# A change to a kernel

A Trainium2 kernel in raw Bass. Each change is traced through the code before it is run; then its result is given, and at the end why.

## The inputs

The reference program's inputs, by name, type and shape:

~~~text
x: float32 [32, 128, 128]
itok_B_34_63: int32 [32]
fside_Bx16xSxS_0: float32 [32, 16, 128, 128]
itok_B_6_14: int32 [32]
mask_Bx1xSxS_bk0: bool [32, 1, 128, 128]
L0_cond_W_ada: float32 [128, 256]
L0_cond_b_ada: float32 [256]
L0_cond_Wq: float32 [128, 128]
L0_cond_bq: float32 [128]
L0_cond_Wk: float32 [128, 128]
L0_cond_bk: float32 [128]
L0_cond_Wv: float32 [128, 128]
L0_cond_bv: float32 [128]
L0_cond_Wo: float32 [128, 128]
L0_cond_bo: float32 [128]
L0_cond_W1: float32 [128, 512]
L0_cond_b1: float32 [512]
L0_cond_W2: float32 [512, 128]
L0_cond_b2: float32 [128]
L0_cond_g2: float32 [128]
L0_cond_beta2: float32 [128]
L1_cond_ln_g: float32 [128]
L1_cond_ln_b: float32 [128]
L1_cond_subj_emb: float32 [32, 64]
L1_cond_hyp_w1: float32 [64, 128]
L1_cond_hyp_b1: float32 [128]
L1_cond_hyp_w2: float32 [128, 128]
L1_cond_hyp_b2: float32 [128]
L1_cond_sty_w1: float32 [128, 64]
L1_cond_sty_b1: float32 [64]
L1_cond_sty_w2: float32 [64, 256]
L1_cond_sty_b2: float32 [256]
L1_cond_router_w: float32 [128, 8]
L1_cond_exp_w1: float32 [8, 128, 512]
L1_cond_exp_b1: float32 [8, 512]
L1_cond_exp_w2: float32 [8, 512, 128]
L1_cond_exp_b2: float32 [8, 128]
~~~

## The kernel

This version passes the check below. Parts that the changes do not touch are left out, as marked.

~~~python
from contextlib import ExitStack
import numpy as np
import concourse.bass as bass
from concourse import mybir
ALU = mybir.AluOpType
ACT = mybir.ActivationFunctionType
AX = mybir.AxisListType
F32 = mybir.dt.float32
BF16 = mybir.dt.bfloat16
I32 = mybir.dt.int32
U32 = mybir.dt.uint32
U8 = mybir.dt.uint8
P = 128
NB = 32
H, HD = 16, 8
FF = 512
NCH = FF // P
E = 8
# ... lines 19 to 21 left out
K_PART = [0, 1, 2, 0, 1, 2, 0, 1]
BK = 64 + NCH
# ... lines 24 to 29 stand in the diff
REGION = TOKENS + P
MAX_TILES = TOPK * TOKENS // P + E - 1
# ... lines 32 to 37 stand in the diff
        self.count = count or (NB if unit == 4 else NB // 2)
    @property
    def v(self):
        return self.i * self.unit + self.c
    def ring(self, r):
        return self.c % r
    def turn(self, r):
        return self.i * (self.unit // r) + self.c // r
    def __bool__(self):
        return not isinstance(self.i, int) or 0 <= self.v < self.count
# ... lines 48 to 56 left out
def wait(eng, sem, value):
    if not isinstance(value, int) or value > 0:
        eng.wait_ge(sem, value)
def wait_first(eng, *options):
    for exists, sem, value in options:
        if exists:
            wait(eng, sem, value)
            return
def settle(eng, n):
# ... lines 66 to 74 stand in the diff
    for s in range(4 * LOOP_TO, LAST_SLOT + 1):
        slot(Slot(s // 4, s % 4))
def all_tiles(eng, slot):
    for s in range(0, 8):
        slot(Slot(s // 4, s % 4))
    with eng.Fori(2, TILES // 4) as i:
        for b in range(4):
            slot(Slot(i, b))
    for s in range(TILES, TILES + 4):
        slot(Slot(s // 4, s % 4))
def build(nc, a, out, phases=3):
    ctx = ExitStack()
    with ctx:
        def sb(name, shape, dt=F32):
            return ctx.enter_context(nc.sbuf_tensor(name, shape, dt))
        def sem(name):
            return ctx.enter_context(nc.semaphore(name))
# ... lines 92 to 96 left out
        before = sb("before", [P, P], BF16)
        ones_b = sb("ones_b", [P, P], BF16)
        m_half = sb("m_half", [P, 4])
# ... lines 100 to 126 stand in the diff
        gamma = sb("gamma", [P, NB, 2])
        beta = sb("beta", [P, NB])
        w_e1 = sb("w_e1", [P, E, FF])
        w_e2 = sb("w_e2", [P, E, NCH, P])
        resid = sb("resid", [P, NB, P])
        b_e1 = sb("b_e1", [P, E, NCH])
# ... lines 133 to 148 left out
        x_in = sb("x_in", [P, 2, 2, P])
# ... lines 150 to 152 left out
        x_t = sb("x_t", [P, 2, 2 * P])
# ... lines 154 to 158 left out
        v_pad = sb("v_pad", [P, 4, 2, 8, VW])
# ... lines 160 to 165 left out
        ctx_t = sb("ctx_t", [P, P])
        x_2b = sb("x_2b", [P, P])
        n_2 = sb("n_2", [P, P])
        h_2 = sb("h_2", [P, P])
# ... lines 170 to 173 left out
        h_f = sb("h_f", [P, P])
# ... lines 175 to 192 left out
        slot_i = sb("slot_i", [P, 2, TOPK], I32)
        def res(n):
            return resid[:, bass.ds(n.v, 1), :].rearrange("p o d -> p (o d)")
# ... lines 196 to 198 left out
        t_ps = [bank("t_ps0"), bank("t_ps1")]
        c_ps = bank("c_ps")
        m0, m1, m2 = bank("m0"), bank("m1"), bank("m2")
# ... lines 202 to 208 stand in the diff
        parts_stored = sem("parts_stored")
        stack_loaded = [sem(f"stack_loaded{r}") for r in range(2)]
        (p_xt, p_xb, p_qk, p_v, p_s, p_t, p_pv, p_den, p_ct, p_wo, p_n2, p_up, p_dn, p_zt, p_rr, p_pos) = (
            sem(n) for n in ("p_xt", "p_xb", "p_qk", "p_v", "p_s", "p_t", "p_pv", "p_den", "p_ct", "p_wo", "p_n2",
                             "p_up", "p_dn", "p_zt", "p_rr", "p_pos"))
        (a_xt, a_qk, a_exp, a_c, a_ct, a_h2, a_tanh, a_ht, a_rr, a_gate, a_hf, a_mask,
         a_part) = (
            sem(n) for n in ("a_xt", "a_qk", "a_exp", "a_c", "a_ct", "a_h2", "a_tanh", "a_ht", "a_rr", "a_gate", "a_hf",
                             "a_mask", "a_part"))
        (v_statf, v_xn, v_xb, v_v, v_part, v_s, v_ctx, v_x2, v_n2, v_u, v_gelu, v_x3, v_z, v_statt,
         v_hf, v_route, v_pos) = (
            sem(n) for n in ("v_statf", "v_xn", "v_xb", "v_v", "v_part", "v_s", "v_ctx", "v_x2", "v_n2",
                             "v_u", "v_gelu", "v_x3", "v_z", "v_statt", "v_hf", "v_route", "v_pos"))
        v_gates = sem("v_gates")
        v_mv, v_posc, v_hf3, v_rt = sem("v_mv"), sem("v_posc"), sem("v_hf3"), sem("v_rt")
        (g_rf, g_r2, g_r3, g_rt, g_sub, g_b2) = (sem(n) for n in ("g_rf", "g_r2", "g_r3", "g_rt", "g_sub", "g_b2"))
        g_rows = [sem(f"g_rows{r}") for r in range(2)]
        z_rows, t_tab, mp_tab = sem("z_rows"), sem("t_tab"), sem("mp_tab")
        b1_ready = sem("b1_ready")
        B1_STEPS = 14
        TAB_STEPS = 27
        rows_loaded = [sem(f"rows_loaded{r}") for r in range(4)]
        (mp_t, mp_up, mp_dn, ma_ht, ma_relu, ma_y, mv_meta, mv_w, mv_u, mv_y) = (
            sem(n) for n in ("mp_t", "mp_up", "mp_dn", "ma_ht", "ma_relu", "ma_y", "mv_meta", "mv_w", "mv_u", "mv_y"))
# ... lines 233 to 266 stand in the diff
                sp.dma_start(x_in[:, j.ring(2)], a["x"][bass.ds(j.v * 2, 2)].rearrange("b t d -> t b d")).then_inc(
                    x_loaded[j.ring(2)], 16)
            def load_mask(j):
                wait(sp, a_mask, j.v - 1)
                settle(sp, j)
                sp.dma_start(mask_u8[:, j.ring(2)], a["mask"][bass.ds(j.v * 2, 2)].rearrange("b q k -> q b k")).then_inc(
# ... lines 273 to 289 left out
            def load_stack(j):
# ... lines 291 to 296 left out
                for hh in range(2):
                    for s0, n_sl in ((0, 3), (3, 3), (6, 2)):
                        rows = slice(64 * hh + HD * s0, 64 * hh + HD * (s0 + n_sl))
                        q_src = bass.AP(tensor=part_scr.tensor, offset=base + Q_PART[s0] * PART + hh * 64 * 2 * P,
                                        ap=[[0, n_sl], [8 * 2 * P, HD], [1, 8 * 2 * P]])
                        k_src = bass.AP(tensor=part_scr.tensor, offset=base + 3 * PART + hh * 64 * 2 * P,
# ... lines 303 to 310 stand in the diff
                sp.dma_start(b_e1[:], a["exp_b1"]).then_inc(e_loaded, 16)
                sp.dma_start(b_e2[:], a["exp_b2"].rearrange("(o e) n -> o e n", o=1).broadcast_to((P, E, P))).then_inc(e_loaded, 16)
            def slot(s):
                if isinstance(s.i, int) and 4 * s.i + s.b == 2:
                    load_experts()
                if s.odd and s.pair(5 + 2):
                    j = s.pair(5 + 2)
                    if not isinstance(j.v, int) or j.v >= 2:
                        load_x(j)
# ... lines 320 to 359 left out
        def _(pool):
# ... lines 361 to 387 left out
            def sub(n, half):
                pool.wait_ge(v_s, 4 * n.v + 2 * half + 2)
                h0 = 8 * half
                sl = score[:, n.ring(4), h0:h0 + 8, :]
                nc.gpsimd.tensor_tensor(sl, sl, top[:, n.ring(2), h0:h0 + 8].unsqueeze(2).broadcast_to((P, 8, P)),
                                        ALU.subtract).then_inc(g_sub, 1)
            def slot(s):
# ... lines 395 to 398 left out
                                            ALU.pow).then_inc(g_r2, 1)
                if s.batch(1):
# ... lines 401 to 407 stand in the diff
                    nc.gpsimd.tensor_tensor(rs_3[:, n.ring(2):n.ring(2) + 1], mv_3[:, n.ring(2), 1:2], m_half[:, 0:1],
                                            ALU.pow).then_inc(g_r3, 1)
# ... lines 410 to 451 left out
        def _(act):
            def once(ins):
                ins.then_inc(pre_act, 1)
            act.wait_ge(pre_dve, 9)
            once(nc.scalar.activation(pre[:, 5], pre[:, 4], ACT.Sin))
            act.wait_ge(pre_act, 1)
# ... lines 458 to 475 stand in the diff
                nc.scalar.activation(prob[:, c % 2], t_ps[c % 2][:, :], ACT.Exp).then_inc(a_exp, 1)
            def slot(s):
                n = s.batch(6)
                if n:
                    act.wait_ge(p_rr, n.v + 1)
                    wait(act, g_rows[n.ring(2)], 32 * n.turn(2))
                    nc.scalar.activation(row[:, n.ring(2), :, 0:P + E],
                                         m0[:, 0:P + E].unsqueeze(1).broadcast_to((P, TOPK, P + E)),
# ... lines 484 to 493 left out
                if n:
                    act.wait_ge(p_n2, n.v + 1)
                    wait(act, p_up, n.v)
                    nc.scalar.activation(h_2[:], m2[:, 0:P], ACT.Identity, bias=cols[:, C_BETA2:C_BETA2 + 1],
                                         scale=cols[:, C_G2:C_G2 + 1]).then_inc(a_h2, 1)
                if not s.odd and s.pair(4):
# ... lines 500 to 502 left out
                    act.wait_ge(pre_act, 3)
                    act.wait_ge(pre_dve, 10)
                    for b in range(2):
                        nc.scalar.activation(x_t[:, j.ring(2), b * P:(b + 1) * P], m0[:, b * P:(b + 1) * P],
                                             ACT.Identity, bias=shift[:, bass.ds(j.v * 2 + b, 1)],
                                             scale=scale1[:, bass.ds(j.v * 2 + b, 1)]).then_inc(a_xt, 1)
# ... lines 509 to 515 stand in the diff
                    nc.scalar.activation(qk_f[:, 2 * P:4 * P], m0[:, 2 * P:4 * P], ACT.Identity,
                                         bias=cols[:, C_BK:C_BK + 1]).then_inc(a_qk, 1)
# ... lines 518 to 523 left out
                if n:
                    act.wait_ge(p_ct, n.v + 1)
                    wait(act, p_wo, n.v)
                    nc.scalar.activation(ctx_t[:], m1[:, 0:P], ACT.Copy).then_inc(a_ct, 1)
# ... lines 528 to 542 left out
                if n:
                    act.wait_ge(p_zt, n.v + 1)
                    nc.scalar.activation(h_t[:, n.ring(2)], m0[:, 0:P], ACT.Identity, bias=cols[:, C_LNB:C_LNB + 1],
                                         scale=cols[:, C_LNG:C_LNG + 1]).then_inc(a_ht, 1)
# ... lines 547 to 550 left out
                if s.odd and s.pair(1):
                    j = s.pair(1)
                    act.wait_ge(mask_loaded[j.ring(2)], 16 * (j.turn(2) + 1))
                    wait(act, p_s, 8 * (j.v - 1))
                    nc.scalar.activation(mask_b[:, j.ring(2)], mask_u8[:, j.ring(2)], ACT.Copy,
# ... lines 556 to 562 stand in the diff
                if n:
                    act.wait_ge(mp_t, n.v + 1)
                    wait(act, mp_up, n.v - 1)
                    nc.scalar.activation(h_mt[:, n.ring(2)], t_ps[n.ring(2)][:, 0:P], ACT.Copy).then_inc(ma_ht, 1)
                n = s.tile(1)
                if n:
                    act.wait_ge(mv_u, n.v + 1)
                    nc.scalar.activation(hid[:, n.ring(2)], hid[:, n.ring(2)], ACT.Relu).then_inc(ma_relu, 1)
# ... lines 571 to 578 left out
        def _(dve):
            seen = [0]
            def once(ins):
# ... lines 582 to 594 stand in the diff
                settle(dve, j)
                for b in range(2):
                    nc.vector.bn_stats(stat_f[:, b], x_in[:, r, b]).then_inc(v_statf, 1)
# ... lines 598 to 602 left out
                wait(dve, g_rf, j.v - 1)
                nc.vector.tensor_scalar(mv_f[:, r, :, 1], mv_f[:, r, :, 1], EPS, None, ALU.add).then_inc(v_statf, 2)
# ... lines 605 to 611 stand in the diff
            c1 = 6.28125
            c2 = float(np.float32(np.floor((two_pi - c1) * 2 ** 20) / 2 ** 20))
            c3 = float(np.float32(two_pi - c1 - c2))
            magic = 1.5 * 2 ** 23
            once(nc.vector.tensor_scalar(pre[:, 2], pre[:, 1], 1.0 / two_pi, cols[:, C_PHASE:C_PHASE + 1],
                                         ALU.mult, ALU.add))
            once(nc.vector.tensor_scalar(pre[:, 2], pre[:, 2], magic, magic, ALU.add, ALU.subtract))
            once(nc.vector.scalar_tensor_tensor(pre[:, 3], pre[:, 2], -c1, pre[:, 1], ALU.mult, ALU.add))
            once(nc.vector.scalar_tensor_tensor(pre[:, 4], pre[:, 2], -c2, pre[:, 3], ALU.mult, ALU.add))
            once(nc.vector.scalar_tensor_tensor(pre[:, 3], pre[:, 2], -c3, pre[:, 4], ALU.mult, ALU.add))
# ... lines 622 to 651 stand in the diff
                wait(dve, p_xt, j.v)
                for b in range(2):
                    nc.vector.tensor_scalar(x_n[:, b], x_in[:, r, b], mv_f[:, r, b, 0:1], rs_f[:, r, b:b + 1],
                                            ALU.subtract, ALU.mult).then_inc(v_xn, 1)
            def scores(n, c):
# ... lines 657 to 661 left out
                for k in range(4):
                    h = 4 * c + k
                    ins = nc.vector.tensor_tensor_reduce(
# ... lines 665 to 667 left out
            def stats(n, src, st, mv, eps, s_, k):
                settle(dve, n)
                nc.vector.bn_stats(st[:], src).then_inc(s_, 1)
# ... lines 671 to 674 left out
                nc.vector.tensor_scalar(mv[:, n.ring(2), 1:2], mv[:, n.ring(2), 1:2], eps, None,
                                        ALU.add).then_inc(s_, 1)
            norm_f(At(2, 0, 0))
            made = [0]
            def make(ins):
# ... lines 680 to 698 stand in the diff
                n = s.batch(3)
                if n:
                    dve.wait_ge(g_r2, n.v + 1)
                    wait(dve, p_n2, n.v)
                    nc.vector.tensor_scalar(n_2[:], res(n), mv_2[:, n.ring(2), 0:1],
                                            rs_2[:, n.ring(2):n.ring(2) + 1], ALU.subtract, ALU.mult).then_inc(v_n2, 1)
                n = s.batch(4)
                if n:
                    dve.wait_ge(p_dn, n.v + 1)
                    dve.wait_ge(g_b2, n.v + 1)
# ... lines 709 to 745 left out
                if n:
                    r = n.ring(2)
                    dve.wait_ge(g_rt, n.v + 1)
                    b_n = beta[:, bass.ds(n.v, 1)]
                    wait(dve, a_hf, n.v)
                    nc.vector.tensor_tensor(coef[:, 0:2], gamma[:, bass.ds(n.v, 1), :].rearrange("p o k -> p (o k)"),
                                            rs_t[:, r:r + 1].broadcast_to((P, 2)), ALU.mult).then_inc(v_hf3, 1)
                    dve.wait_ge(v_hf3, n.v + 1)
                    nc.vector.scalar_tensor_tensor(coef[:, 2:3], mv_t[:, r, 0:1], coef[:, 1:2], b_n,
                                                   ALU.mult, ALU.add).then_inc(v_hf, 1)
                if not s.odd and s.pair(4):
                    j = s.pair(4)
# ... lines 758 to 764 stand in the diff
                    for b in range(2):
                        r = (2 * j.c + b) % 4
                        wait(dve, p_pv, 4 * (j.v * 2 + b - 3))
# ... lines 768 to 774 stand in the diff
                n = s.batch(4)
                if n:
                    dve.wait_ge(g_r3, n.v + 1)
                    wait(dve, p_zt, n.v)
                    nc.vector.tensor_scalar(z_3[:], res(n), mv_3[:, n.ring(2), 0:1],
                                            rs_3[:, n.ring(2):n.ring(2) + 1], ALU.subtract, ALU.mult).then_inc(v_z, 1)
# ... lines 781 to 815 left out
                if n:
                    dve.wait_ge(p_wo, n.v + 1)
                    nc.vector.tensor_tensor(res(n), m1[:, 0:P], res(n),
                                            ALU.add).then_inc(v_x2, 1)
                    dve.wait_ge(v_x2, 4 * n.v + 1)
                    stats(n, res(n), stat_2, mv_2, EPS, v_x2, 4)
# ... lines 822 to 826 left out
                    norm_f(s.pair(5))
                n = s.batch(4)
# ... lines 829 to 835 stand in the diff
                ins.then_inc(t_tab, n)
                dve.wait_ge(t_tab, steps[0])
            V = nc.vector
            dve.wait_ge(v_pos, 2 * NB)
            table(V.tensor_scalar(pad_f[:], count[:], iota_p[:, 0:1], None, ALU.add))
            table(V.tensor_copy(pad_i[:], pad_f[:]))
            table(V.tensor_tensor(tl[:, 0], count[:], base_e[:], ALU.subtract))
            table(V.tensor_scalar(tl[:, 1], tl[:, 0], 1.0 / P, 0.5 - 0.5 / P, ALU.mult, ALU.add))
            table(V.tensor_scalar(tl[:, 1], tl[:, 1], magic, magic, ALU.add, ALU.subtract))
# ... lines 845 to 869 left out
            def tile_slot(s):
# ... lines 871 to 882 left out
                if n:
# ... lines 884 to 886 left out
                    b1 = b_e1[:, bass.ds(e, 1), :].rearrange("p o c -> p (o c)").unsqueeze(2).broadcast_to((P, NCH, P))
# ... lines 888 to 890 left out
                if n:
# ... lines 892 to 894 left out
                    nc.vector.tensor_tensor(y_b[:, n.ring(2)], [m0, m1][n.ring(2)][:, 0:P],
                                            b_e2[:, bass.ds(e, 1), :].rearrange("p o d -> p (o d)"),
                                            ALU.add).then_inc(mv_y, 1)
            all_tiles(dve, tile_slot)
            for c in range(4):
                dve.wait_ge(y_loaded[c], 32)
                for k in range(TOPK):
                    nc.vector.tensor_tensor(resid[:, 8 * c:8 * c + 8, :], resid[:, 8 * c:8 * c + 8, :],
                                            score[:, c, 8 * k:8 * k + 8, :], ALU.add).then_inc(summed, 1)
                    dve.wait_ge(summed, 2 * c + k + 1)
        @block.tensor
        def _(pe):
            mm = nc.tensor.matmul
            pe.wait_ge(c_loaded, 16 * N_C)
# ... lines 909 to 932 stand in the diff
                    pe.wait_ge(stack_loaded[j_r], 16 * 12 * (n.i + n.c // 4 + 1))
                    pe.wait_ge(a_mask, n.i * 2 + n.c // 2 + 1)
                wait(pe, v_s, 4 * n.v + c - 1)
                ps = s_ps[c % 2]
                mm(ps[:, :], ident_b[:], mask_b[:, j_r, b].unsqueeze(1).broadcast_to((P, 4, P)), start=True, stop=False,
                   skip_group_check=True)
                for k in range(2):
                    pr = 2 * c + k
                    ins = mm(ps[:, k * 2 * P:(k + 1) * 2 * P], q_st[:, j_r, pr, b * P:(b + 1) * P],
                             k_st[:, j_r, :, pr, b * P:(b + 1) * P], start=False, stop=True,
                             skip_group_check=True)
                ins.then_inc(p_s, 1)
            def turn(n, c):
# ... lines 946 to 948 left out
                for k in range(4):
                    ins = pe.transpose(t_ps[c % 2][:, k * P:(k + 1) * P], score[:, n.ring(4), 4 * c + k, :], ident[:])
                ins.then_inc(p_t, 1)
            def values(n, c):
# ... lines 953 to 956 left out
                for k in range(4):
                    h = 4 * c + k
                    ins = mm(c_ps[0:VW, (h // 8) * P:(h // 8 + 1) * P], v_pad[:, n.ring(4), h // 8, h % 8, :],
                             prob[:, c % 2, k * P:(k + 1) * P], start=(h % 8 == 0), stop=(h % 8 == 7))
                ins.then_inc(p_pv, 1)
            def slot(s):
# ... lines 963 to 969 left out
                if not s.odd and s.pair(4):
# ... lines 971 to 973 left out
                    for b in range(2):
                        ins = pe.transpose(m0[:, b * P:(b + 1) * P], x_n[:, b], ident[:])
                    ins.then_inc(p_xt, 1)
                if s.odd and s.pair(3):
# ... lines 978 to 985 stand in the diff
                    wait_first(pe, (s.batch(7), v_pos, 2 * s.batch(7).v + 1), (s.batch(3), v_x2, 4 * s.batch(3).v + 1))
                    for t in range(2):
                        ins = pe.transpose(m1[:, t * VW:(t + 1) * VW], ctx_u[:, t * P:(t + 1) * P], ident[0:VW, 0:VW])
                    ins.then_inc(p_den, 1)
                if s.batch(3):
# ... lines 991 to 993 left out
                    pe.transpose(m2[:, 0:P], n_2[:], ident[:]).then_inc(p_n2, 1)
# ... lines 995 to 1000 left out
                if not s.odd and s.pair(4):
                    j = s.pair(4)
                    pe.wait_ge(a_xt, 2 * j.v + 2)
                    for b in range(2):
                        ins = pe.transpose(m0[:, b * P:(b + 1) * P], x_t[:, j.ring(2), b * P:(b + 1) * P], ident[:])
                    ins.then_inc(p_xb, 1)
                if s.odd and s.pair(1):
# ... lines 1008 to 1014 stand in the diff
                    d = s.batch(2)
                    pe.wait_ge(v_ctx, 2 * d.v + 2)
                    pe.transpose(m1[:, 0:P], ctx_n[:], ident[:]).then_inc(p_ct, 1)
# ... lines 1018 to 1028 stand in the diff
                    turn(p, 2)
                if n:
                    scores(n, 2)
                if s.batch(4):
                    d = s.batch(4)
                    pe.wait_ge(v_z, d.v + 1)
                    wait_first(pe, (not s.odd and s.pair(4), v_xb, s.pair(4).v + 1),
                               (s.odd and s.pair(1), v_v, 2 * s.pair(1).v + 2), rr6, zt5)
                    pe.transpose(m0[:, 0:P], z_3[:], ident[:]).then_inc(p_zt, 1)
# ... lines 1038 to 1044 stand in the diff
                    turn(p, 3)
                if n:
                    scores(n, 3)
                if s.batch(5):
                    d = s.batch(5)
# ... lines 1050 to 1056 stand in the diff
                    wait_first(pe, (s.batch(2), v_x2, 4 * s.batch(2).v + 1), (s.batch(7), v_pos, 2 * s.batch(7).v + 1))
                    mm(m1[:, 0:E], before[:], hot_b[:], start=True, stop=True)
                    mm(m1[:, E:2 * E], ones_b[:], hot_b[:], start=True, stop=True).then_inc(p_pos, 1)
                if s.batch(3):
                    d = s.batch(3)
                    pe.wait_ge(v_gelu, d.v + 1)
                    for c in range(NCH):
                        ins = mm(m2[:, 0:P], act_1[:, c], w_2[:, c], start=(c == 0), stop=(c == NCH - 1))
# ... lines 1065 to 1071 stand in the diff
            pe.wait_ge(t_tab, TAB_STEPS)
            pe.wait_ge(e_loaded, 16 * N_E)
            def tile_slot(s):
                n = s.tile(1)
                if n:
# ... lines 1077 to 1079 left out
                    for c in range(NCH):
                        ins = mm(s_ps[n.ring(2)][:, c * P:(c + 1) * P], w_now[:, n.ring(2), c * P:(c + 1) * P],
                                 h_mt[:, n.ring(2)], start=True, stop=True)
                    ins.then_inc(mp_up, 1)
# ... lines 1084 to 1089 left out
                if n:
# ... lines 1091 to 1093 left out
                    for c in range(NCH):
                        ins = mm([m0, m1][n.ring(2)][:, 0:P], hid[:, n.ring(2), c],
                                 w_e2[:, bass.ds(e, 1), c, :].rearrange("p o d -> p (o d)"),
                                 start=(c == 0), stop=(c == NCH - 1))
                    ins.then_inc(mp_dn, 1)
            all_tiles(pe, tile_slot)
def kernel(**inputs):
    import concourse.bacc as _bacc
    from concourse.bass_utils import run_bass_kernel_spmd as _run
    def heads_last(w):
        return w.reshape(w.shape[:-1] + (8, 2, HD)).transpose(*range(w.ndim - 1), w.ndim, w.ndim + 1, w.ndim - 1).reshape(
            w.shape)
    get = {k: np.asarray(v) for k, v in inputs.items()}
# ... lines 1107 to 1127 stand in the diff
         for k, v in arrays.items()}
    out = nc.dram_tensor("out_0_dram", (NB, P, P), F32, kind="ExternalOutput").ap()
    build(nc, a, out)
    r = _run(nc, [arrays], core_ids=[0])
    return r.results[0]["out_0_dram"]
~~~

## The check

Each version is built for the chip and then run in the instruction-level simulator with its race detector on. The run must end, and the outputs must be finite and agree with the reference within bounds. A version can fail by a data race, a semaphore race, a deadlock, NaN or inf, wrong values, a read of memory that it has not written, or a refusal by the build. The simulator fills memory that was never written with NaN and refuses most reads of bytes that still belong to an earlier tile.

## Change 1, to the kernel above

~~~diff
--- before.py
+++ after.py
@@ -24,6 +24,9 @@
 VC = HD + 1
 VW = 8 * VC
 MASKED = -3.0e38
+W_WIDTH = [2 * P, P, P, P, P, P, 64, 8]
+W_AT = [sum(W_WIDTH[:k]) for k in range(len(W_WIDTH))]
+W_COLS = sum(W_WIDTH)
 ROW = 138
 DEST, GATE = 136, 137
 TOKENS = NB * P
@@ -32,6 +35,9 @@
 TILES = -(-MAX_TILES // 4) * 4
 NOWHERE = 4 * TOPK * TOKENS
 EPS, EPS_T = 1e-5, 1e-8
+(C_BADA_S, C_BADA_H, C_BQ, C_BK, C_G2, C_BETA2, C_LNG, C_LNB, C_HB1, C_HB2, C_SB1, C_SB2G, C_SB2B, C_FREQ,
+ C_PHASE) = range(15)
+N_COLS = 15
 class At:
     def __init__(self, unit, i, c, count=None):
         self.unit, self.i, self.c = unit, i, c
@@ -66,9 +72,11 @@
     if not isinstance(n.i, int):
         eng.nop(nofuse=True)
 FIRST_SLOT, LOOP_FROM, LOOP_TO, LAST_SLOT = -4, 2, 6, 38
-def all_slots(eng, slot):
+def all_slots(eng, slot, after=None):
     for s in range(FIRST_SLOT, 4 * LOOP_FROM):
         slot(Slot(s // 4, s % 4))
+        if after and s in after:
+            after[s]()
     with eng.Fori(LOOP_FROM, LOOP_TO) as i:
         for b in range(4):
             slot(Slot(i, b))
@@ -100,27 +108,23 @@
         iota_e = sb("iota_e", [P, E])
         iota_p = sb("iota_p", [P, 1])
         dest_tab = sb("dest_tab", [P, NB, TOPK])
-        w_ada = sb("w_ada", [P, 2 * P])
-        w_q, w_k, w_v, w_o = (sb(n, [P, P]) for n in ("w_q", "w_k", "w_v", "w_o"))
+        w_sq = sb("w_sq", [P, W_COLS])
+        w_ada, w_q, w_k, w_v, w_o, hyp_w2, sty_w1, w_r = (
+            w_sq[:, at:at + n] for at, n in zip(W_AT, W_WIDTH))
         w_1 = sb("w_1", [P, FF])
         w_2 = sb("w_2", [P, NCH, P])
-        w_r = sb("w_r", [P, E])
-        cols = sb("cols", [P, 16])
-        (C_BADA_S, C_BADA_H, C_BQ, C_BK, C_G2, C_BETA2, C_LNG, C_LNB, C_HB1, C_HB2, C_SB1, C_SB2G, C_SB2B,
-         C_FREQ, C_PHASE, C_B1) = range(16)
+        cols = sb("cols", [P, N_COLS])
         b1_f = sb("b1_f", [BK, P])
         b1_r = sb("b1_r", [BK, 2, P])
         b1_t = sb("b1_t", [BK, 3, P], BF16)
         b1_p = sb("b1_p", [BK, P], BF16)
         sel = sb("sel", [BK, NCH, P], BF16)
-        bv_bc, bo_bc, b2_bc = (sb(n, [P, P]) for n in ("bv_bc", "bo_bc", "b2_bc"))
-        t_i = sb("t_i", [P, NB], I32)
-        id_i = sb("id_i", [NB, NB], I32)
+        rows_bc = sb("rows_bc", [P, 3, P])
+        bv_bc, bo_bc, b2_bc = (rows_bc[:, k] for k in range(3))
+        ints = sb("ints", [P, 2, NB], I32)
         subj = sb("subj", [NB, 64])
-        hyp_w1 = sb("hyp_w1", [64, P])
-        hyp_w2 = sb("hyp_w2", [P, P])
-        sty_w1 = sb("sty_w1", [P, 64])
-        sty_w2 = sb("sty_w2", [64, 2 * P])
+        w_64 = sb("w_64", [64, 3 * P])
+        hyp_w1, sty_w2 = w_64[:, 0:P], w_64[:, P:3 * P]
         pre = sb("pre", [P, 12, NB])
         scale1 = sb("scale1", [P, NB])
         shift = sb("shift", [P, NB])
@@ -202,7 +206,7 @@
         w_loaded, c_loaded, e_loaded = sem("w_loaded"), sem("c_loaded"), sem("e_loaded")
         const_ready = sem("const_ready")
         dve_const = sem("dve_const")
-        pre_dve, pre_act, pre_pe = sem("pre_dve"), sem("pre_act"), sem("pre_pe")
+        pre_dve, pre_act, pre_pe, style_dve = sem("pre_dve"), sem("pre_act"), sem("pre_pe"), sem("style_dve")
         x_loaded = [sem(f"x_loaded{r}") for r in range(2)]
         mask_loaded = [sem(f"mask_loaded{r}") for r in range(2)]
         bias_loaded = [sem(f"bias_loaded{r}") for r in range(4)]
@@ -233,34 +237,25 @@
         y_out = [sem(f"y_out{r}") for r in range(4)]
         y_loaded = [sem(f"y_loaded{r}") for r in range(4)]
         summed, stored = sem("summed"), sem("stored")
-        N_C, N_E, N_W = 30, 4, 6
+        N_C, N_E, N_W = 3, 4, 8
         PART = P * 2 * P
         block = ctx.enter_context(nc.Block())
         @block.sync
         def _(sp):
-            n = 0
-            sp.dma_start(t_i[:], a["timestep"].rearrange("(o b) -> o b", o=1).broadcast_to((P, NB))).then_inc(c_loaded, 16)
-            sp.dma_start(id_i[:], a["subject"].rearrange("(o b) -> o b", o=1).broadcast_to((NB, NB))).then_inc(c_loaded, 16)
-            small = [(C_FREQ, a["freq"]), (C_PHASE, a["phase"]), (C_BADA_S, a["b_ada"][0:P]), (C_BADA_H, a["b_ada"][P:2 * P]),
-                     (C_BQ, a["bq"]), (C_BK, a["bk"]), (C_G2, a["g2"]), (C_BETA2, a["beta2"]), (C_LNG, a["ln_g"]),
-                     (C_LNB, a["ln_b"]), (C_HB1, a["hyp_b1"]), (C_HB2, a["hyp_b2"]),
-                     (C_SB2G, a["sty_b2"][0:P]), (C_SB2B, a["sty_b2"][P:2 * P])]
-            for c, src in small:
-                sp.dma_start(cols[:, c:c + 1], src.rearrange("(p o) -> p o", o=1)).then_inc(c_loaded, 16)
-            sp.dma_start(cols[0:64, C_SB1:C_SB1 + 1], a["sty_b1"].rearrange("(p o) -> p o", o=1)).then_inc(c_loaded, 16)
-            sp.dma_start(w_ada[:], a["w_ada"]).then_inc(c_loaded, 16)
-            for dst, src in ((bv_bc, a["bv"]), (bo_bc, a["bo"]), (b2_bc, a["b2"])):
-                sp.dma_start(dst[:], src.rearrange("(o b) -> o b", o=1).broadcast_to((P, P))).then_inc(c_loaded, 16)
-            for dst, src in ((subj, a["subj_emb"]), (hyp_w1, a["hyp_w1"]), (hyp_w2, a["hyp_w2"]), (sty_w1, a["sty_w1"]),
-                             (sty_w2, a["sty_w2"])):
-                sp.dma_start(dst[:], src).then_inc(c_loaded, 16)
-            for dst, src in ((w_q, a["wq"]), (w_k, a["wk"]), (w_v, a["wv"]), (w_o, a["wo"])):
-                sp.dma_start(dst[:], src).then_inc(c_loaded, 16)
+            def load(dst, src, sem_):
+                sp.dma_start(dst, src).then_inc(sem_, 16)
+            load(ints[:], a["ints"].rearrange("(o k) b -> o k b", o=1).broadcast_to((P, 2, NB)), c_loaded)
+            load(cols[:], a["cols"], c_loaded)
+            load(x_in[:, 0], a["x"][0:2].rearrange("b t d -> t b d"), x_loaded[0])
+            load(w_sq[:], a["w_sq"], c_loaded)
+            load(x_in[:, 1], a["x"][2:4].rearrange("b t d -> t b d"), x_loaded[1])
+            load(rows_bc[:], a["rows"].rearrange("(o k) d -> o k d", o=1).broadcast_to((P, 3, P)), w_loaded)
+            load(subj[:], a["subj_emb"], w_loaded)
+            load(w_64[:], a["w_64"], w_loaded)
+            load(w_1[:], a["w1"], w_loaded)
+            load(w_2[:], a["w2"].rearrange("(c p) n -> p c n", p=P), w_loaded)
             for k in range(3):
-                sp.dma_start(b1_f[32 * k:32 * k + NCH], a["b1"]).then_inc(w_loaded, 16)
-            sp.dma_start(w_1[:], a["w1"]).then_inc(w_loaded, 16)
-            sp.dma_start(w_2[:], a["w2"].rearrange("(c p) n -> p c n", p=P)).then_inc(w_loaded, 16)
-            sp.dma_start(w_r[:], a["router_w"]).then_inc(w_loaded, 16)
+                load(b1_f[32 * k:32 * k + NCH], a["b1"], w_loaded)
             def load_x(j):
                 wait(sp, v_xn, 2 * (j.v - 1))
                 settle(sp, j)
@@ -303,8 +298,6 @@
                                         ap=[[PART, n_sl], [8 * 2 * P, HD], [1, 8 * 2 * P]])
                         sp.dma_start(q_st[rows, r].rearrange("p a t -> p (a t)"), q_src).then_inc(stack_loaded[r], 16)
                         sp.dma_start(k_st[rows, r, hh].rearrange("p a t -> p (a t)"), k_src).then_inc(stack_loaded[r], 16)
-            load_x(At(2, 0, 0))
-            load_x(At(2, 0, 1))
             def load_experts():
                 sp.dma_start(w_e1[:], a["exp_w1"].rearrange("e p n -> p e n")).then_inc(e_loaded, 16)
                 sp.dma_start(w_e2[:], a["exp_w2"].rearrange("e (c p) n -> p e c n", p=P)).then_inc(e_loaded, 16)
@@ -401,7 +394,7 @@
                     sub(s.batch(1), 1)
                 if n:
                     wait(pool, v_x3, 4 * (n.v - 1) + 1)
-                    nc.gpsimd.tensor_tensor(x_2b[:], res(n), b2_bc[:], ALU.add).then_inc(g_b2, 1)
+                    nc.gpsimd.tensor_tensor(x_2b[:], res(n), b2_bc, ALU.add).then_inc(g_b2, 1)
                 n = s.batch(4)
                 if n:
                     pool.wait_ge(v_x3, 4 * n.v + 4)
@@ -458,18 +451,23 @@
             once(nc.scalar.activation(pre[:, 6], pre[:, 5], ACT.Silu))
             act.wait_ge(pre_pe, 2)
             once(nc.scalar.activation(shift[:], m1[:, 0:NB], ACT.Identity, bias=cols[:, C_BADA_H:C_BADA_H + 1]))
-            act.wait_ge(pre_pe, 4)
-            once(nc.scalar.activation(pre[:, 7], m1[:, 0:NB], ACT.Relu, bias=cols[:, C_HB1:C_HB1 + 1]))
-            act.wait_ge(pre_pe, 5)
-            once(nc.scalar.activation(pre[:, 8], m0[:, 0:NB], ACT.Identity, bias=cols[:, C_HB2:C_HB2 + 1]))
-            act.wait_ge(pre_pe, 6)
-            once(nc.scalar.activation(pre[0:64, 9], m1[0:64, 0:NB], ACT.Relu, bias=cols[0:64, C_SB1:C_SB1 + 1]))
-            act.wait_ge(pre_pe, 8)
-            once(nc.scalar.activation(beta[:], m1[:, 0:NB], ACT.Identity, bias=cols[:, C_SB2B:C_SB2B + 1]))
-            act.wait_ge(pre_dve, 14)
-            once(nc.scalar.activation(pre[:, 10], pre[:, 1], ACT.Exp))
-            act.wait_ge(pre_act, 8)
-            once(nc.scalar.activation(pre[:, 11], pre[:, 10], ACT.Ln, bias=1.0))
+            def style_1():
+                act.wait_ge(pre_pe, 4)
+                once(nc.scalar.activation(pre[:, 7], t_ps[0][:, 0:NB], ACT.Relu, bias=cols[:, C_HB1:C_HB1 + 1]))
+            def style_2():
+                act.wait_ge(pre_pe, 5)
+                once(nc.scalar.activation(pre[:, 8], t_ps[1][:, 0:NB], ACT.Identity, bias=cols[:, C_HB2:C_HB2 + 1]))
+            def style_3():
+                act.wait_ge(pre_pe, 6)
+                once(nc.scalar.activation(pre[0:64, 9], c_ps[0:64, 0:NB], ACT.Relu, bias=cols[0:64, C_SB1:C_SB1 + 1]))
+            def style_4():
+                act.wait_ge(pre_pe, 8)
+                once(nc.scalar.activation(beta[:], t_ps[1][:, 0:NB], ACT.Identity, bias=cols[:, C_SB2B:C_SB2B + 1]))
+            def style_5():
+                act.wait_ge(style_dve, 4)
+                once(nc.scalar.activation(pre[:, 10], pre[:, 1], ACT.Exp))
+                act.wait_ge(pre_act, 8)
+                once(nc.scalar.activation(pre[:, 11], pre[:, 10], ACT.Ln, bias=1.0))
             def exps(n, c):
                 act.wait_ge(p_t, 4 * n.v + c + 1)
                 wait(act, p_pv, 4 * n.v + c - 1)
@@ -509,7 +507,7 @@
                 if s.odd and s.pair(3):
                     j = s.pair(3)
                     act.wait_ge(p_qk, j.v + 1)
-                    act.wait_ge(pre_dve, 13)
+                    act.wait_ge(pre_dve, 11)
                     wait(act, v_part, 4 * j.v)
                     nc.scalar.activation(qk_f[:, 0:2 * P], m0[:, 0:2 * P], ACT.Identity,
                                          bias=cols[:, C_BQ:C_BQ + 1], scale=float(HD) ** -0.5).then_inc(a_qk, 1)
@@ -556,7 +554,7 @@
                                          scale=MASKED).then_inc(a_mask, 1)
                 if p:
                     exps(p, 3)
-            all_slots(act, slot)
+            all_slots(act, slot, {-3: style_1, -2: style_2, -1: style_3, 0: style_4, 1: style_5})
             act.wait_ge(t_tab, TAB_STEPS)
             def tile_slot(s):
                 n = s.tile(0)
@@ -582,13 +580,6 @@
                 ins.then_inc(pre_dve, 1)
                 seen[0] += 1
                 dve.wait_ge(pre_dve, seen[0])
-            vz = v_pad[:].rearrange("p r t h c -> p (r t h c)")
-            nc.vector.memset(vz, 0.0).then_inc(dve_const, 1)
-            dve.wait_ge(dve_const, 1)
-            for r in range(4):
-                for t in range(2):
-                    nc.vector.memset(bass.AP(tensor=v_pad, offset=(r * 2 + t) * 8 * VW + HD,
-                                             ap=[[4 * 2 * 8 * VW, P], [VW + VC, 8], [1, 1]]), 1.0).then_inc(dve_const, 1)
             def stats_f(j):
                 r = j.ring(2)
                 dve.wait_ge(x_loaded[r], 16 * (j.turn(2) + 1))
@@ -605,7 +596,7 @@
             stats_f(At(2, 0, 0))
             dve.wait_ge(c_loaded, 16 * N_C)
             dve.wait_ge(const_ready, 10)
-            once(nc.vector.tensor_copy(pre[:, 0], t_i[:]))
+            once(nc.vector.tensor_copy(pre[:, 0], ints[:, 0]))
             once(nc.vector.tensor_scalar(pre[:, 0], pre[:, 0], 0.01, 4000.0, ALU.mult, ALU.mult))
             once(nc.vector.tensor_scalar(pre[:, 1], pre[:, 0], cols[:, C_FREQ:C_FREQ + 1], None, ALU.mult))
             two_pi = 2 * np.pi
@@ -622,30 +613,37 @@
             dve.wait_ge(pre_dve, 8)
             nc.vector.tensor_scalar(pre[:, 2], cols[:, C_PHASE:C_PHASE + 1].broadcast_to((P, NB)), two_pi, None,
                                     ALU.mult).then_inc(dve_const, 1)
-            dve.wait_ge(dve_const, 10)
+            dve.wait_ge(dve_const, 1)
             nc.vector.tensor_tensor(pre[:, 4], pre[:, 3], pre[:, 2], ALU.add).then_inc(dve_const, 1)
-            dve.wait_ge(dve_const, 11)
+            dve.wait_ge(dve_const, 2)
             once(nc.vector.tensor_scalar(pre[:, 4], pre[:, 4], float(np.float32(3.1415925)),
                                          -float(np.float32(3.1415925)), ALU.min, ALU.max))
             dve.wait_ge(pre_pe, 1)
             once(nc.vector.tensor_scalar(scale1[:], m0[:, 0:NB], cols[:, C_BADA_S:C_BADA_S + 1], 1.0,
                                          ALU.add, ALU.add))
-            once(nc.vector.tensor_scalar(pre[0:NB, 2], id_i[:], iota_p[0:NB, 0:1], None, ALU.is_equal))
-            dve.wait_ge(pre_pe, 3)
-            once(nc.vector.tensor_copy(pre[0:64, 3], m0[0:64, 0:NB]))
             once(nc.vector.tensor_scalar(cols[:, C_BQ:C_BQ + 1], cols[:, C_BQ:C_BQ + 1], float(HD) ** -0.5, None,
                                          ALU.mult))
-            dve.wait_ge(pre_pe, 7)
-            nc.vector.tensor_scalar(gamma[:, :, 0], m0[:, 0:NB], cols[:, C_SB2G:C_SB2G + 1], None,
-                                    ALU.add).then_inc(dve_const, 1)
-            dve.wait_ge(dve_const, 12)
-            nc.vector.tensor_scalar(pre[:, 0], gamma[:, :, 0], -1.0, None, ALU.mult).then_inc(dve_const, 1)
-            dve.wait_ge(dve_const, 13)
-            once(nc.vector.tensor_tensor(pre[:, 1], pre[:, 0], gamma[:, :, 0], ALU.min))
-            dve.wait_ge(pre_act, 9)
-            once(nc.vector.scalar_tensor_tensor(gamma[:, :, 0], gamma[:, :, 0], 0.0, pre[:, 11], ALU.max, ALU.add))
-            once(nc.vector.tensor_scalar(gamma[:, :, 0], gamma[:, :, 0], EPS_T, None, ALU.add))
-            once(nc.vector.tensor_scalar(gamma[:, :, 1], gamma[:, :, 0], -1.0, None, ALU.mult))
+            once(nc.vector.tensor_scalar(pre[0:NB, 2], ints[0:NB, 1], iota_p[0:NB, 0:1], None, ALU.is_equal))
+            styled = [0]
+            def style(ins):
+                styled[0] += 1
+                ins.then_inc(style_dve, 1)
+                dve.wait_ge(style_dve, styled[0])
+            def style_0():
+                dve.wait_ge(pre_pe, 3)
+                style(nc.vector.tensor_copy(pre[0:64, 3], c_ps[0:64, 0:NB]))
+            def style_4():
+                dve.wait_ge(pre_pe, 7)
+                style(nc.vector.tensor_scalar(gamma[:, :, 0], t_ps[0][:, 0:NB], cols[:, C_SB2G:C_SB2G + 1], None,
+                                              ALU.add))
+                style(nc.vector.tensor_scalar(pre[:, 0], gamma[:, :, 0], -1.0, None, ALU.mult))
+                style(nc.vector.tensor_tensor(pre[:, 1], pre[:, 0], gamma[:, :, 0], ALU.min))
+            def style_5():
+                dve.wait_ge(pre_act, 9)
+                style(nc.vector.scalar_tensor_tensor(gamma[:, :, 0], gamma[:, :, 0], 0.0, pre[:, 11],
+                                                     ALU.max, ALU.add))
+                style(nc.vector.tensor_scalar(gamma[:, :, 0], gamma[:, :, 0], EPS_T, None, ALU.add))
+                style(nc.vector.tensor_scalar(gamma[:, :, 1], gamma[:, :, 0], -1.0, None, ALU.mult))
             def norm_f(j):
                 r = j.ring(2)
                 dve.wait_ge(g_rf, j.v + 1)
@@ -680,19 +678,19 @@
                 made[0] += 1
                 ins.then_inc(b1_ready, 1)
                 dve.wait_ge(b1_ready, made[0])
-            dve.wait_ge(w_loaded, 16 * N_W)
-            make(nc.vector.memset(b1_p[:], 0.0))
-            make(nc.vector.memset(sel[:], 0.0))
-            for k in range(3):
+            def b1_part(k):
                 rows = slice(32 * k, 32 * k + NCH)
-                src = b1_f[rows] if k == 0 else b1_r[rows, k - 1]
+                if k == 0:
+                    dve.wait_ge(w_loaded, 16 * N_W)
+                    make(nc.vector.memset(b1_p[:], 0.0))
+                    make(nc.vector.memset(sel[:], 0.0))
+                src = b1_f[rows]
                 for m in range(k):
-                    r_src = b1_f[rows] if m == 0 else b1_r[rows, m - 1]
-                    make(nc.vector.tensor_copy(b1_t[rows, m], r_src))
-                    make(nc.vector.tensor_tensor(b1_r[rows, m], r_src, b1_t[rows, m], ALU.subtract))
+                    make(nc.vector.tensor_copy(b1_t[rows, m], src))
+                    make(nc.vector.tensor_tensor(b1_r[rows, m], src, b1_t[rows, m], ALU.subtract))
+                    src = b1_r[rows, m]
                 make(nc.vector.tensor_copy(b1_p[rows], src))
                 make(nc.vector.tensor_copy(sel[rows], ident_b[rows, rows].unsqueeze(2).broadcast_to((NCH, NCH, P))))
-            assert made[0] == B1_STEPS
             def slot(s):
                 if s.batch(0):
                     scores(s.batch(0), 0)
@@ -758,7 +756,7 @@
                     dve.wait_ge(p_xb, j.v + 1)
                     nc.vector.tensor_tensor(resid[:, bass.ds(j.v * 2, 2), :],
                                             m0[:, 0:2 * P].rearrange("p (b d) -> p b d", b=2),
-                                            bo_bc[:].unsqueeze(1).broadcast_to((P, 2, P)), ALU.add).then_inc(v_xb, 1)
+                                            bo_bc.unsqueeze(1).broadcast_to((P, 2, P)), ALU.add).then_inc(v_xb, 1)
                 if s.odd and s.pair(1):
                     j = s.pair(1)
                     dve.wait_ge(p_v, j.v + 1)
@@ -768,7 +766,7 @@
                         dst = bass.AP(tensor=v_pad, offset=r * 2 * 8 * VW,
                                       ap=[[4 * 2 * 8 * VW, P], [8 * VW, 2], [VW + VC, 8], [1, HD]])
                         nc.vector.tensor_tensor(dst, m0[:, b * P:(b + 1) * P].rearrange("p (t h d) -> p t h d", t=2, d=HD),
-                                                bv_bc[:].rearrange("p (t h d) -> p t h d", t=2, d=HD),
+                                                bv_bc.rearrange("p (t h d) -> p t h d", t=2, d=HD),
                                                 ALU.add).then_inc(v_v, 1)
                 if s.batch(0):
                     scores(s.batch(0), 2)
@@ -829,7 +827,15 @@
                 if n:
                     dve.wait_ge(a_ht, n.v + 1)
                     stats(n, h_t[:, n.ring(2)], stat_t, mv_t, EPS_T, v_statt, 3)
-            all_slots(dve, slot)
+            def pad_values():
+                nc.vector.memset(v_pad[:].rearrange("p r t h c -> p (r t h c)"), 0.0).then_inc(dve_const, 1)
+                dve.wait_ge(dve_const, 3)
+                for r in range(4):
+                    for t in range(2):
+                        nc.vector.memset(bass.AP(tensor=v_pad, offset=(r * 2 + t) * 8 * VW + HD,
+                                                 ap=[[4 * 2 * 8 * VW, P], [VW + VC, 8], [1, 1]]), 1.0).then_inc(dve_const, 1)
+            all_slots(dve, slot, {-4: lambda: (style_0(), pad_values()), -2: lambda: b1_part(0), -1: lambda: b1_part(1),
+                                  0: style_4, 1: style_5, 2: lambda: b1_part(2)})
             steps = [0]
             def table(ins, n=1):
                 steps[0] += n
@@ -909,24 +915,26 @@
             pe.wait_ge(pre_act, 2)
             mm(m0[:, 0:NB], w_ada[:, 0:P], pre[:, 6], start=True, stop=True).then_inc(pre_pe, 1)
             mm(m1[:, 0:NB], w_ada[:, P:2 * P], pre[:, 6], start=True, stop=True).then_inc(pre_pe, 1)
-            pe.wait_ge(pre_dve, 11)
-            mm(m0[0:64, 0:NB], subj[:], pre[0:NB, 2], start=True, stop=True).then_inc(pre_pe, 1)
+            pe.wait_ge(w_loaded, 16 * N_W)
             pe.wait_ge(pre_dve, 12)
-            pe.wait_ge(pre_act, 3)
-            mm(m1[:, 0:NB], hyp_w1[:], pre[0:64, 3], start=True, stop=True).then_inc(pre_pe, 1)
-            pe.wait_ge(pre_act, 4)
-            mm(m0[:, 0:NB], hyp_w2[:], pre[:, 7], start=True, stop=True).then_inc(pre_pe, 1)
-            pe.wait_ge(pre_act, 5)
-            mm(m1[0:64, 0:NB], sty_w1[:], pre[:, 8], start=True, stop=True).then_inc(pre_pe, 1)
-            pe.wait_ge(pre_act, 6)
-            mm(m0[:, 0:NB], sty_w2[:, 0:P], pre[0:64, 9], start=True, stop=True).then_inc(pre_pe, 1)
-            mm(m1[:, 0:NB], sty_w2[:, P:2 * P], pre[0:64, 9], start=True, stop=True).then_inc(pre_pe, 1)
-            pe.wait_ge(pre_dve, 16)
-            pe.wait_ge(pre_act, 7)
-            pe.wait_ge(dve_const, 9)
-            pe.wait_ge(b1_ready, B1_STEPS)
-            pe.wait_ge(const_ready, 17)
-            pe.wait_ge(w_loaded, 16 * N_W)
+            mm(c_ps[0:64, 0:NB], subj[:], pre[0:NB, 2], start=True, stop=True).then_inc(pre_pe, 1)
+            def style_1():
+                pe.wait_ge(style_dve, 1)
+                mm(t_ps[0][:, 0:NB], hyp_w1, pre[0:64, 3], start=True, stop=True).then_inc(pre_pe, 1)
+            def style_2():
+                pe.wait_ge(pre_act, 4)
+                mm(t_ps[1][:, 0:NB], hyp_w2, pre[:, 7], start=True, stop=True).then_inc(pre_pe, 1)
+            def style_3():
+                pe.wait_ge(pre_act, 5)
+                mm(c_ps[0:64, 0:NB], sty_w1, pre[:, 8], start=True, stop=True).then_inc(pre_pe, 1)
+                pe.wait_ge(const_ready, 17)
+            def style_4():
+                pe.wait_ge(pre_act, 6)
+                mm(t_ps[0][:, 0:NB], sty_w2[:, 0:P], pre[0:64, 9], start=True, stop=True).then_inc(pre_pe, 1)
+                mm(t_ps[1][:, 0:NB], sty_w2[:, P:2 * P], pre[0:64, 9], start=True, stop=True).then_inc(pre_pe, 1)
+                pe.wait_ge(style_dve, 2)
+                pe.wait_ge(pre_act, 7)
+                pe.wait_ge(dve_const, 11)
             def scores(n, c):
                 j_r, b = (n.c // 2) % 2, n.c % 2
                 if c == 0:
@@ -978,8 +986,8 @@
                     j = s.pair(3)
                     pe.wait_ge(a_xt, 2 * j.v + 2)
                     wait_first(pe, rr6, zt5, (True, v_xb, s.pair(3).v + 1))
-                    mm(m0[:, 0:2 * P], w_q[:], x_t[:, j.ring(2)], start=True, stop=True)
-                    mm(m0[:, 2 * P:4 * P], w_k[:], x_t[:, j.ring(2)], start=True, stop=True).then_inc(p_qk, 1)
+                    mm(m0[:, 0:2 * P], w_q, x_t[:, j.ring(2)], start=True, stop=True)
+                    mm(m0[:, 2 * P:4 * P], w_k, x_t[:, j.ring(2)], start=True, stop=True).then_inc(p_qk, 1)
                 if s.batch(2):
                     d = s.batch(2)
                     pe.wait_ge(a_c, d.v + 1)
@@ -1008,7 +1016,7 @@
                     j = s.pair(1)
                     wait_first(pe, (s.pair(3), a_qk, 2 * s.pair(3).v + 2), rr6, zt5)
                     for b in range(2):
-                        ins = mm(m0[:, b * P:(b + 1) * P], x_t[:, j.ring(2), b * P:(b + 1) * P], w_v[:],
+                        ins = mm(m0[:, b * P:(b + 1) * P], x_t[:, j.ring(2), b * P:(b + 1) * P], w_v,
                                  start=True, stop=True)
                     ins.then_inc(p_v, 1)
                 if s.batch(2):
@@ -1018,11 +1026,12 @@
                 if s.batch(3):
                     d = s.batch(3)
                     pe.wait_ge(a_h2, d.v + 1)
+                    mm(m2[:, :], b1_p[:], sel[:].rearrange("p c t -> p (c t)"), start=True, stop=False,
+                       skip_group_check=True)
                     for c in range(NCH):
-                        mm(m2[:, c * P:(c + 1) * P], w_1[:, c * P:(c + 1) * P], h_2[:], start=(c == 0), stop=False,
-                           skip_group_check=True)
-                    mm(m2[:, :], b1_p[:], sel[:].rearrange("p c t -> p (c t)"), start=False, stop=True,
-                       skip_group_check=True).then_inc(p_up, 1)
+                        ins = mm(m2[:, c * P:(c + 1) * P], w_1[:, c * P:(c + 1) * P], h_2[:], start=False, stop=True,
+                                 skip_group_check=True)
+                    ins.then_inc(p_up, 1)
                 if p:
                     values(p, 1)
                 if p:
@@ -1038,7 +1047,7 @@
                 if s.batch(2):
                     d = s.batch(2)
                     pe.wait_ge(a_ct, d.v + 1)
-                    mm(m1[:, 0:P], ctx_t[:], w_o[:], start=True, stop=True).then_inc(p_wo, 1)
+                    mm(m1[:, 0:P], ctx_t[:], w_o, start=True, stop=True).then_inc(p_wo, 1)
                 if p:
                     values(p, 2)
                 if p:
@@ -1050,7 +1059,7 @@
                     pe.wait_ge(a_hf, d.v + 1)
                     wait_first(pe, (s.batch(4), a_ht, s.batch(4).v + 1), rr6)
                     pe.transpose(m0[:, 0:P], h_f[:], ident[:])
-                    mm(m0[:, P:P + E], h_f[:], w_r[:], start=True, stop=True).then_inc(p_rr, 1)
+                    mm(m0[:, P:P + E], h_f[:], w_r, start=True, stop=True).then_inc(p_rr, 1)
                 if s.batch(6):
                     d = s.batch(6)
                     pe.wait_ge(v_route, 3 * d.v + 3)
@@ -1065,7 +1074,8 @@
                     ins.then_inc(p_dn, 1)
                 if p:
                     values(p, 3)
-            all_slots(pe, slot)
+            all_slots(pe, slot, {-3: style_1, -2: style_2, -1: style_3, 0: style_4,
+                                 2: lambda: pe.wait_ge(b1_ready, B1_STEPS)})
             pe.wait_ge(t_tab, TAB_STEPS - 1)
             mm(c_ps[0:1, 0:P], tc[:, 1:2], ident[:], start=True, stop=True)
             mm(c_ps[0:1, P:2 * P], tc[:, 7:8], ident[:], start=True, stop=True).then_inc(mp_tab, 1)
@@ -1107,21 +1117,27 @@
     half = P // 2
     freq = np.exp(np.arange(half, dtype=np.float32) * np.float32(-np.log(10000.0) / (half - 1))).astype(np.float32)
     arrays = {
-        "x": get["x"], "timestep": get["itok_B_34_63"].astype(np.int32), "bias": get["fside_Bx16xSxS_0"],
-        "subject": get["itok_B_6_14"].astype(np.int32),
-        "mask": get["mask_Bx1xSxS_bk0"].reshape(NB, P, P),
-        "freq": np.concatenate([freq, freq]), "phase": np.repeat(np.array([0.0, 0.25], np.float32), half),
-        "wq": heads_last(get["L0_cond_Wq"]), "wk": heads_last(get["L0_cond_Wk"]),
-        "bq": heads_last(get["L0_cond_bq"]), "bk": heads_last(get["L0_cond_bk"]),
+        "x": get["x"], "bias": get["fside_Bx16xSxS_0"], "mask": get["mask_Bx1xSxS_bk0"].reshape(NB, P, P),
+        "ints": np.stack([get["itok_B_34_63"].astype(np.int32), get["itok_B_6_14"].astype(np.int32)]),
     }
-    for name, key in (("w_ada", "W_ada"), ("b_ada", "b_ada"), ("wv", "Wv"), ("bv", "bv"), ("wo", "Wo"), ("bo", "bo"),
-                      ("w1", "W1"), ("b1", "b1"), ("w2", "W2"), ("b2", "b2"), ("g2", "g2"), ("beta2", "beta2")):
-        arrays[name] = get["L0_cond_" + key]
-    get["L1_cond_exp_b1"] = get["L1_cond_exp_b1"].reshape(E, NCH, P).transpose(2, 0, 1)
-    arrays["b1"] = arrays["b1"].reshape(NCH, P)
-    for name in ("ln_g", "ln_b", "subj_emb", "hyp_w1", "hyp_b1", "hyp_w2", "hyp_b2", "sty_w1", "sty_b1", "sty_w2",
-                 "sty_b2", "router_w", "exp_w1", "exp_b1", "exp_w2", "exp_b2"):
-        arrays[name] = get["L1_cond_" + name]
+    a0 = {k[8:]: v for k, v in get.items() if k.startswith("L0_cond_")}
+    a1 = {k[8:]: v for k, v in get.items() if k.startswith("L1_cond_")}
+    columns = {
+        C_FREQ: np.concatenate([freq, freq]), C_PHASE: np.repeat(np.array([0.0, 0.25], np.float32), half),
+        C_BADA_S: a0["b_ada"][0:P], C_BADA_H: a0["b_ada"][P:], C_BQ: heads_last(a0["bq"]), C_BK: heads_last(a0["bk"]),
+        C_G2: a0["g2"], C_BETA2: a0["beta2"], C_LNG: a1["ln_g"], C_LNB: a1["ln_b"], C_HB1: a1["hyp_b1"],
+        C_HB2: a1["hyp_b2"], C_SB1: np.concatenate([a1["sty_b1"], np.zeros(half, np.float32)]),
+        C_SB2G: a1["sty_b2"][0:P], C_SB2B: a1["sty_b2"][P:]}
+    arrays["cols"] = np.stack([columns[c] for c in range(N_COLS)], axis=1)
+    arrays["w_sq"] = np.concatenate([a0["W_ada"], heads_last(a0["Wq"]), heads_last(a0["Wk"]), a0["Wv"], a0["Wo"],
+                                     a1["hyp_w2"], a1["sty_w1"], a1["router_w"]], axis=1)
+    arrays["w_64"] = np.concatenate([a1["hyp_w1"], a1["sty_w2"]], axis=1)
+    arrays["rows"] = np.stack([a0["bv"], a0["bo"], a0["b2"]])
+    arrays["w1"], arrays["w2"] = a0["W1"], a0["W2"]
+    arrays["b1"] = a0["b1"].reshape(NCH, P)
+    arrays["exp_b1"] = a1["exp_b1"].reshape(E, NCH, P).transpose(2, 0, 1)
+    for name in ("subj_emb", "exp_w1", "exp_w2", "exp_b2"):
+        arrays[name] = a1[name]
     nc = _bacc.Bacc("TRN2", target_bir_lowering=False, num_devices=1)
     arrays = {f"in_{k}_dram": np.ascontiguousarray(v) for k, v in arrays.items()}
     a = {k[3:-5]: nc.dram_tensor(k, v.shape, mybir.dt.from_np(v.dtype), kind="ExternalInput").ap()
~~~

### Trace

1. Hunks in order.
   - New `W_WIDTH`, `W_AT`, `W_COLS`, and module-level `C_*` (15, `C_B1` gone); `all_slots` gains `after`.
   - SBUF: `w_sq`, `rows_bc`, `ints`, `w_64` replace separate tensors.
   - New semaphore `style_dve`; `N_C` 30→3, `N_W` 6→8.
   - SP loads rewritten; `load_x` for pairs 0 and 1 becomes two plain loads.
   - ACT: style activations move into callbacks, reading `t_ps[0]`, `t_ps[1]`, `c_ps`; the `pre_dve` 13 wait becomes 11.
   - DVE: `v_pad` memsets, style steps and `b1` splitting move into callbacks; `dve_const` values are renumbered.
   - PE: style matmuls move into callbacks; the bias matmul goes first in the `p_up` group; a `b1_ready` wait comes after slot 2.
   - Host arrays are packed.

2. Load counts. On `c_loaded`: `ints`, `cols`, `w_sq` = 3 = `N_C`. On `w_loaded`: `rows_bc`, `subj`, `w_64`, `w_1`, `w_2`, three `b1_f` = 8 = `N_W`. `x_loaded[0]` and `[1]` get 16 each; `stats_f` awaits `16 * (j.turn(2) + 1)` = 16. `slot` guards `load_x` with `j.v >= 2`, so nothing is loaded twice. All waits on the two shared sems ask for the full total, so early partial completions cannot satisfy them.

3. Packing. Widths 256, 128×5, 64, 8 sum to 968; host order W_ada, Wq, Wk, Wv, Wo, hyp_w2, sty_w1, router_w matches. `w_64` is hyp_w1 (64×128) then sty_w2 (64×256). `rows` order bv, bo, b2 matches. `cols` stacks 15 vectors of 128; `sty_b1` is padded with 64 zeros. `ints` row 0 is timestep, row 1 subject, matching `ints[:, 0]` and `ints[0:NB, 1]`. `load_x`'s source rearrangement is repeated for batches 0:2 and 2:4. The names `subj_emb`, `exp_w1`, `exp_w2`, `exp_b1`, `exp_b2`, `b1`, `w1`, `w2` are all still created.

4. `pre_dve` count. Old waits fix numbers: scale1 was 10 (ACT awaits `pre_dve, 10`), the id compare 11, the copy 12, C_BQ 13. New: scale1 10, C_BQ 11, compare 12. ACT's q bias wait of 11 covers C_BQ; PE's subject matmul awaits 12. `once` uses `seen[0]`, unaffected by the move.

5. `dve_const`. Previously memset plus 8 = 9, then 10, 11. Now phase 1, sum 2, pad memset 3, ones 4–11. PE awaits 11 in `style_4`. `pad_values` waits 3 before ones, so zeros and ones are ordered. Who writes `v_pad` before that? The first v writes stand under `s.odd and s.pair(1)` in DVE. If pair lag is 1 and pairs advance every two slots, x_t appears at `pair(4)`, even; pair 0 at slot 0 would give `pair(4)` at slot −4+4... The first slot is −4, so `pair(4)` with v = 0 falls at slot −4, `pair(3)` odd at −3, `pair(1)` odd at −1. `pad_values` runs after slot −4 on DVE, before the `v_v` write at slot −1 in the same queue. Is the write after the memset awaited? DVE's eight ones-memsets carry increments 4–11 with no wait after them on DVE, but the v writes touch columns 0:HD, disjoint from column HD. The zero memset was awaited at 3. So the overlap is closed.

6. `style_dve`. Copy 1; gamma 2, negate 3, min 4; max-add 5, then 6, 7. PE `style_1` awaits 1; PE `style_4` awaits 2, meaning `t_ps[0]` was read; ACT `style_5` awaits 4. Every `style` waits on its own count.

7. `pre_act` and `pre_pe`. ACT: Sin 1, Silu 2, shift 3, then 4, 5, 6, beta 7, Exp 8, Ln 9. PE: 1, 2, subject 3, then 4, 5, 6, 7, 8. The waits 4, 5, 6 / 3..8 / 7, 8, 9 match. Could the callbacks cycle? PE after −3 needs DVE after −4; ACT after −3 needs PE after −3; PE after −2 needs ACT after −3; ACT after −2 needs PE after −2; likewise at −1. PE after 0 needs ACT after −1, then awaits `style_dve` 2 (DVE after 0, needing only its own `pre_pe` 7) and `pre_act` 7 (ACT after 0). DVE after 1 needs `pre_act` 9, set by ACT after 1, which needs `style_dve` 4 from DVE after 0. Apart from these callback waits, a deadlock could come from an engine waiting inside slot k for something another engine issues after a blocked callback. PE at −3 waits for DVE at −4; DVE's slot −4 awaits `p_xb` 1 from PE's slot −4, which precedes the callback. DVE slot −1 needs PE slot −1 `p_v`; ACT slot 0 needs PE slot 0; all precede the callbacks.

8. PSUM reuse by style: do `t_ps` and `c_ps` clash with attention? Batch 0's scores stand under `s.batch(0)`, so slot 0; `p` is plausibly `batch(1)`, slot 1. `turn` writes `t_ps[0]`, and `values` writes `c_ps`, from slot 1. PE's `style_4` after slot 0 waits `style_dve` 2 (read of `t_ps[0]`), `pre_act` 7 (read of `t_ps[1]`) before slot 1. `c_ps` was read by ACT at `pre_act` 6, awaited too. Within the chain, `c_ps` rewritten in `style_3` follows DVE's copy: `style_dve` 1 awaited by `style_1`. `t_ps[0]` in `style_4` follows `pre_act` 4, `t_ps[1]` follows `pre_act` 5. The line defining `p` is left out.

9. m0/m1 after startup. `m0` read for scale1 was previously followed by waits before the loop. Now PE awaits `pre_dve` 12 before the subject matmul, covering scale1 at 10. `m1` is read by ACT's shift (`pre_act` 3); is it overwritten before that? First `m1` use is the `ctx_u` transposes under `s.batch(2)` at slot ≥2, after PE's `pre_act` 7. Closed.

10. Waits removed at PE's head: `const_ready, 17` moves to `style_3`, after slot −1; `pre_dve 16`, `b1_ready` move. The wait `pre_dve` 12 implies DVE passed `const_ready, 10`, so PE's first transposes with `ident` inherit that wait. Which constants are numbered 11–17 is left out. `ident_b` was already read by DVE under 10 alone. Slot 0's scores come after 17. Nothing printed puts `ident` beyond 10.

11. `bo_bc`, `bv_bc`, `b2_bc` move from `c_loaded` to `w_loaded`. DVE reads `bo_bc` at slot −4 before its own `w_loaded` wait. But it first awaits `p_xb`, and PE issued that matmul after `pe.wait_ge(w_loaded, 16 * N_W)`. `bv_bc` goes through `p_v` the same way. Pool's read of `b2_bc` adds `res(n)`, which exists only after PE results; its printed wait does not bind at n.v = 0, and the others are left out.

12. `b1_part`: k=0 makes 2 + 2 = 4, k=1 2 + 2 = 4, k=2 4 + 2 = 6; total 14 = `B1_STEPS`. `src` walks `b1_f`, `b1_r[rows, 0]`, `b1_r[rows, 1]`, as before. The last part runs after slot 2 on DVE; PE waits 14 after slot 2, before batch 0's `p_up` at slot 3. DVE's slot 2 needs only PE work up to slot 2, so no cycle forms.

13. The reordered group: the bias matmul covers all 512 columns with `start=True`, then four matmuls with `start=False` add. The Trainium skill's PSUM page says `first_mm` clears the bank's bits and overwrites, and later matmuls add where the bits are set; all 512 columns are set. `stop` has no effect on hardware by that page. `p_up` rides on the last matmul, and matmuls complete in order. `b1_p` and `sel` are memset whole first.

14. `gamma` and `beta` are read for `coef` with batch lag past 3. DVE's `style_5` ran after slot 1, having awaited `pre_act` 9, which covers beta at 7; each gamma step was awaited. `pre[:, 3]` rewritten by `style_0` follows the awaited sum at `dve_const` 2. SBUF shrinks slightly, so no sum is needed.

15. Weighing: counts, aliases and callback order all close. The riskiest new access is style's use of `t_ps`/`c_ps` beside attention, closed by PE's `style_dve` 2 and `pre_act` 7 waits before slot 1. Residual doubt lies in the unseen constant numbering and the unseen slot offsets. The forecast is that the version passes.

Verdict before the run: it passes the check (chance of passing: 82 in 100).

### Result

The version passed the check.

## Why change 1 passed

A near version failed with a data race:

~~~text
RaceCondition: Single-core race (core 0)
WRITE(pre) without proper synchronization with prior op READ(pre) which is PE instruction #2, but this WRITE is only synchronized with PE instructions through #1.
Prior Instruction I-5999 :  PE Matmult out=[dt.float32@m1_set:[[512, 128], [1, 32]]] in=[dt.float32@pre_set+192:[[384, 128], [1, 32]], dt.float32@w_sq_set+128:[[968, 128], [1, 128]]] start_tensor_calc=True stop_tensor_calc=True tile_size=(128, 128) tile_position=(0, 0)  update:S[pre_pe]++1
[cut]
~~~

From that version to this one:

~~~diff
--- before.py
+++ after.py
@@ -624,5 +624,5 @@
             once(nc.vector.tensor_scalar(cols[:, C_BQ:C_BQ + 1], cols[:, C_BQ:C_BQ + 1], float(HD) ** -0.5, None,
                                          ALU.mult))
-            once(nc.vector.tensor_scalar(pre[0:NB, 6], ints[0:NB, 1], iota_p[0:NB, 0:1], None, ALU.is_equal))
+            once(nc.vector.tensor_scalar(pre[0:NB, 2], ints[0:NB, 1], iota_p[0:NB, 0:1], None, ALU.is_equal))
             styled = [0]
             def style(ins):
@@ -918,5 +918,5 @@
             pe.wait_ge(w_loaded, 16 * N_W)
             pe.wait_ge(pre_dve, 12)
-            mm(c_ps[0:64, 0:NB], subj[:], pre[0:NB, 6], start=True, stop=True).then_inc(pre_pe, 1)
+            mm(c_ps[0:64, 0:NB], subj[:], pre[0:NB, 2], start=True, stop=True).then_inc(pre_pe, 1)
             def style_1():
                 pe.wait_ge(style_dve, 1)
~~~

The subject compare `tensor_scalar(pre[0:NB, 2], ints[0:NB, 1], ...)` reuses a column of `pre` while PE may still be at work. At that point DVE has taken only `dve.wait_ge(pre_pe, 1)`, so only the first `w_ada` matmul is known to be done; the second, for `shift`, may still be reading `pre[:, 6]`.

Column 2 is safe because its earlier readers are all on DVE and DVE has awaited each of them. The last is the sum into `pre[:, 4]`, followed by `dve.wait_ge(dve_const, 2)`. PE first reads column 2 in the subject matmul, after `pe.wait_ge(pre_dve, 12)`, and the compare is that 12th increment.

The near version put the compare in `pre[0:NB, 6]`. Its message names the conflict: a WRITE of `pre` synchronized with PE only through #1, against a READ by #2, whose input `pre_set+192` is column 6 (6 × 32) and whose weights are `w_sq_set+128`, the second half of `w_ada`. That the write is the compare follows from the differing lines, since the message's other end is cut. The rule is from the message: a write must be ordered after the last reader of the same bytes, and a wait on increment 1 does not cover matmul 2.

On a chip. No chip run of this version is shown, and a pass in the simulator leaves that open.

The trace in hindsight. The forecast was right. Steps 4 and 6 to 9 carried it by recounting the semaphores and following the style banks. The trace never tested the compare's column: step 14 closes only `pre[:, 3]`, and step 15 names `t_ps`/`c_ps` as the riskiest access, so the risk shown by the near run went unexamined.

One phrase is false. Step 10 says "`pre_dve 16`, `b1_ready` move"; the `pre_dve` 16 wait is deleted, `pre_dve` now ends at 12, and PE's `style_dve` waits reach only 2.

Step 8 (where `p` begins), step 10 (constants 11 to 17), step 11 (Pool's other waits) and step 14 ("batch lag past 3") rested on left-out lines. The pass shows no fault there in the simulator.

To carry over. When a startup step writes into a column of a shared scratch tensor, list every engine that last read that column and check that the writer's wait reaches that reader's increment, not just an earlier one by the same engine.
